# Rescheduling the nearest-neighbour stage: distance, similarity, degree and scaled-row steps spread across the turns of VectorE and ScalarE

A Trainium2 kernel in raw Bass, reviewed for correctness before it was run.

## The reference

~~~python
import numpy as np
import jax
import jax.numpy as jnp
def _softmax(x, axis=-1):
    return jax.nn.softmax(x, axis=axis)
def _gelu(x):
    return jax.nn.gelu(x, approximate=True)
def _silu(x):
    return jax.nn.silu(x)
def _sigmoid(x):
    return jax.nn.sigmoid(x)
def _layernorm(x, axis=-1, eps=1e-05):
    m = jnp.mean(x, axis=axis, keepdims=True)
    v = jnp.var(x, axis=axis, keepdims=True)
    return (x - m) / jnp.sqrt(v + eps)
def _scatter_add(tgt, idx, src, axis=0):
    return tgt.at[idx].add(src)
def _segment_sum(src, seg, n):
    return jax.ops.segment_sum(src, seg, n)
kernel_name = 'mk_adj_preln_d4_adj_r2_d4a346'
def setup_inputs(seed: int=0):
    np.random.seed(seed)
    _w = jnp.asarray
    def _rec_inputs():
        import jax
        import jax.numpy as jnp
        _gk = jax.random.key(seed)
        x = -0.000929 + 1 * jax.random.normal(jax.random.fold_in(_gk, 1), (4096, 128), jnp.float32)
        _a = jax.random.bernoulli(jax.random.fold_in(_gk, 2), 0.00390625, (4096, 4096))
        _a = jnp.logical_or(_a, jnp.eye(4096, dtype=bool))
        _af = _a.astype(jnp.float32)
        adj = _af
        return (x, adj)
    x, adj = _rec_inputs()
    def _L0_gnn_setup():
        import jax, jax.numpy as jnp
        import numpy as np
        N = 4096
        F_IN = 128
        F_OUT = 128
        BLOCK = 64
        def _graph_pool(out, adj):
            neg = jnp.asarray(jnp.finfo(out.dtype).min, out.dtype)
            def body(_, adj_blk):
                masked = jnp.where(adj_blk[:, :, None] != 0, out[None, :, :], neg)
                return (None, jnp.max(masked, axis=1))
            _, blocks = jax.lax.scan(body, None, adj.reshape(N // BLOCK, BLOCK, N))
            return blocks.reshape(N, out.shape[-1])
        key = jax.random.key(seed)
        k_in, k_adj, k_w, k_b = jax.random.split(key, 4)
        x = jax.random.normal(k_in, (N, F_IN), dtype=jnp.float32)
        adj = (jax.random.uniform(k_adj, (N, N)) < 0.01).astype(jnp.float32)
        adj = adj.at[jnp.arange(N), jnp.arange(N)].set(1.0)
        stdv = 1.0 / np.sqrt(F_OUT)
        weight = jax.random.uniform(k_w, (F_IN, F_OUT), minval=-stdv, maxval=stdv, dtype=jnp.float32)
        bias = jax.random.uniform(k_b, (F_OUT,), minval=-stdv, maxval=stdv, dtype=jnp.float32)
        return {'input': x, 'adj': adj, 'weight': weight, 'bias': bias}
    _L0_gnn_all = _L0_gnn_setup()
    _L0_gnn_in = {k: v for k, v in _L0_gnn_all.items() if k in ('weight', 'bias')}
    del _L0_gnn_all
    def _L1_gnn_setup():
        import jax, jax.numpy as jnp
        import numpy as np
        N = 8192
        F_IN = 128
        F_OUT = 128
        key = jax.random.key(seed)
        k1, k2, k3 = jax.random.split(key, 3)
        x = jax.random.normal(k1, (N, F_IN), dtype=jnp.float32)
        adj = jax.random.uniform(k2, (N, N), dtype=jnp.float32)
        stdv = 1.0 / np.sqrt(F_OUT)
        w = jax.random.uniform(k3, (2 * F_IN, F_OUT), dtype=jnp.float32, minval=-stdv, maxval=stdv)
        return {'input': x, 'adj': adj, 'weight': w}
    _L1_gnn_all = _L1_gnn_setup()
    _L1_gnn_in = {k: v for k, v in _L1_gnn_all.items() if k in ('weight',)}
    del _L1_gnn_all
    def _L2_gnn_setup():
        import jax, jax.numpy as jnp
        import numpy as np
        EPS = 1e-05
        MIN_NORM = 1e-15
        def _norm(x):
            return jnp.maximum(jnp.linalg.norm(x, axis=-1, keepdims=True), MIN_NORM)
        def _artanh(x):
            return jnp.arctanh(jnp.clip(x, -1.0 + EPS, 1.0 - EPS))
        def expmap0(u):
            un = _norm(u)
            return jnp.tanh(un) * u / un
        def logmap0(y):
            yn = _norm(y)
            return _artanh(yn) * y / yn
        def mobius_matvec(W, x):
            mx = x @ W
            xn = _norm(x)
            mxn = _norm(mx)
            res = jnp.tanh(mxn / xn * _artanh(xn)) * mx / mxn
            zero = jnp.all(mx == 0.0, axis=-1, keepdims=True)
            return jnp.where(zero, 0.0, res)
        def mobius_scalar_mul(r, x):
            xn = _norm(x)
            return jnp.tanh(r * _artanh(xn)) * x / xn
        def _clamp_abs(x, eps=1e-10):
            return jnp.where(x >= 0.0, jnp.maximum(x, eps), jnp.minimum(x, -eps))
        key = jax.random.key(seed)
        k1, k2, k3 = jax.random.split(key, 3)
        N, D_IN, D_OUT = (4096, 128, 128)
        AVG_DEG = 64.0
        v = 0.1 * jax.random.normal(k1, (N, D_IN), dtype=jnp.float32)
        X = expmap0(v)
        mask = (jax.random.uniform(k2, (N, N)) < AVG_DEG / N).astype(jnp.float32)
        mask = mask + jnp.eye(N, dtype=jnp.float32)
        A_hat = mask / mask.sum(-1, keepdims=True)
        W = jax.random.uniform(k3, (D_IN, D_OUT), dtype=jnp.float32)
        return {'X': X, 'A_hat': A_hat, 'W': W}
    _L2_gnn_all = _L2_gnn_setup()
    _L2_gnn_in = {k: v for k, v in _L2_gnn_all.items() if k in ('W',)}
    del _L2_gnn_all
    def _L3_gnn_setup():
        import jax, jax.numpy as jnp
        import numpy as np
        def _lap_mul(A, x):
            d = 1.0 / jnp.sqrt(jnp.sum(A, axis=-1))
            return d[:, None] * (A @ (d[:, None] * x))
        key = jax.random.key(seed)
        k1, k2, k3, k4, k5, k6 = jax.random.split(key, 6)
        N, D_IN, D_OUT = (2048, 128, 128)
        x = jax.random.normal(k1, (N, D_IN), dtype=jnp.float32)
        A = jax.random.uniform(k2, (N, N), dtype=jnp.float32)
        s1 = 1.0 / np.sqrt(D_IN)
        W1 = jax.random.uniform(k3, (D_IN, D_OUT), minval=-s1, maxval=s1, dtype=jnp.float32)
        b1 = jax.random.uniform(k4, (D_OUT,), minval=-s1, maxval=s1, dtype=jnp.float32)
        W2 = jax.random.uniform(k5, (D_IN, D_OUT), minval=-s1, maxval=s1, dtype=jnp.float32)
        b2 = jax.random.uniform(k6, (D_OUT,), minval=-s1, maxval=s1, dtype=jnp.float32)
        return {'x': x, 'A': A, 'W1': W1, 'b1': b1, 'W2': W2, 'b2': b2, 'sigma': 1, 'k': 4}
    _L3_gnn_all = _L3_gnn_setup()
    _L3_gnn_in = {k: v for k, v in _L3_gnn_all.items() if k in ('W1', 'b1', 'W2', 'b2')}
    del _L3_gnn_all
    return {'x': x, 'adj': adj, 'L0_gnn_weight': _L0_gnn_in['weight'], 'L0_gnn_bias': _L0_gnn_in['bias'], 'L1_gnn_weight': _L1_gnn_in['weight'], 'L2_gnn_W': _L2_gnn_in['W'], 'L3_gnn_W1': _L3_gnn_in['W1'], 'L3_gnn_b1': _L3_gnn_in['b1'], 'L3_gnn_W2': _L3_gnn_in['W2'], 'L3_gnn_b2': _L3_gnn_in['b2']}
def reference(x, adj, L0_gnn_weight, L0_gnn_bias, L1_gnn_weight, L2_gnn_W, L3_gnn_W1, L3_gnn_b1, L3_gnn_W2, L3_gnn_b2):
    import jax
    import jax.numpy as jnp
    def _L0_gnn_ref(input, adj, weight, bias):
        import jax, jax.numpy as jnp
        import numpy as np
        N = 4096
        F_IN = 128
        F_OUT = 128
        BLOCK = 64
        def _graph_pool(out, adj):
            neg = jnp.asarray(jnp.finfo(out.dtype).min, out.dtype)
            def body(_, adj_blk):
                masked = jnp.where(adj_blk[:, :, None] != 0, out[None, :, :], neg)
                return (None, jnp.max(masked, axis=1))
            _, blocks = jax.lax.scan(body, None, adj.reshape(N // BLOCK, BLOCK, N))
            return blocks.reshape(N, out.shape[-1])
        h = input @ weight
        out = jnp.maximum(adj @ h + bias, 0.0)
        return _graph_pool(out, adj)
    def _L1_gnn_ref(input, adj, weight):
        import jax, jax.numpy as jnp
        import numpy as np
        N = 8192
        F_IN = 128
        F_OUT = 128
        support = adj @ input
        h = jnp.concatenate([input, support], axis=1)
        return h @ weight
    def _L2_gnn_ref(X, A_hat, W):
        import jax, jax.numpy as jnp
        import numpy as np
        EPS = 1e-05
        MIN_NORM = 1e-15
        def _norm(x):
            return jnp.maximum(jnp.linalg.norm(x, axis=-1, keepdims=True), MIN_NORM)
        def _artanh(x):
            return jnp.arctanh(jnp.clip(x, -1.0 + EPS, 1.0 - EPS))
        def expmap0(u):
            un = _norm(u)
            return jnp.tanh(un) * u / un
        def logmap0(y):
            yn = _norm(y)
            return _artanh(yn) * y / yn
        def mobius_matvec(W, x):
            mx = x @ W
            xn = _norm(x)
            mxn = _norm(mx)
            res = jnp.tanh(mxn / xn * _artanh(xn)) * mx / mxn
            zero = jnp.all(mx == 0.0, axis=-1, keepdims=True)
            return jnp.where(zero, 0.0, res)
        def mobius_scalar_mul(r, x):
            xn = _norm(x)
            return jnp.tanh(r * _artanh(xn)) * x / xn
        def _clamp_abs(x, eps=1e-10):
            return jnp.where(x >= 0.0, jnp.maximum(x, eps), jnp.minimum(x, -eps))
        XW = mobius_matvec(W, X)
        sq = jnp.sum(XW * XW, axis=-1, keepdims=True)
        gamma = 2.0 / jnp.maximum(1.0 - sq, EPS)
        nominator = A_hat @ (gamma * XW)
        denominator = _clamp_abs(A_hat @ (gamma - 1.0))
        two_mean = nominator / denominator
        m = mobius_scalar_mul(0.5, two_mean)
        r = A_hat.sum(-1, keepdims=True)
        AXW = mobius_scalar_mul(r, m)
        return expmap0(jax.nn.relu(logmap0(AXW)))
    def _L3_gnn_ref(x, A, W1, b1, W2, b2, sigma, k):
        import jax, jax.numpy as jnp
        import numpy as np
        def _lap_mul(A, x):
            d = 1.0 / jnp.sqrt(jnp.sum(A, axis=-1))
            return d[:, None] * (A @ (d[:, None] * x))
        z = _lap_mul(A, x) @ W1 + b1
        z = jax.nn.leaky_relu(z, negative_slope=0.1)
        sq = jnp.sum(z * z, axis=-1)
        d2 = sq[:, None] + sq[None, :] - 2.0 * (z @ z.T)
        d2 = jnp.maximum(d2, 0.0)
        S = jnp.sqrt(d2 + 1e-10)
        S = jnp.exp(-S / (2.0 * sigma))
        order = jnp.argsort(-S, axis=-1)
        ranks = jnp.argsort(order, axis=-1)
        S = jnp.where(ranks < k, S, 0.0)
        A2 = S + A
        out = _lap_mul(A2, x) @ W2 + b2
        return out
    h = jnp.maximum(_layernorm(x, axis=-1), 0.0)
    x = x + _L0_gnn_ref(h, adj, L0_gnn_weight, L0_gnn_bias)
    h = jnp.maximum(_layernorm(x, axis=-1), 0.0)
    x = x + _L1_gnn_ref(h, adj, L1_gnn_weight)
    h = jnp.maximum(_layernorm(x, axis=-1), 0.0)
    x = x + _L2_gnn_ref(h, adj, L2_gnn_W)
    h = jnp.maximum(_layernorm(x, axis=-1), 0.0)
    x = x + _L3_gnn_ref(h, adj, L3_gnn_W1, L3_gnn_b1, L3_gnn_W2, L3_gnn_b2, 1, 4)
    return x
_drawn_inputs = setup_inputs
def setup_inputs(seed=0):
    import zlib
    import numpy as np
    out = dict(_drawn_inputs(seed))
    spreads = {}
    factors = {'L0_gnn_bias': 5.577,
     'L2_gnn_W': 8.0,
     'L3_gnn_W1': 8.0,
     'L3_gnn_b1': 8.0,
     'L3_gnn_b2': 8.0}
    for name, (base, spread) in spreads.items():
        noise = np.random.default_rng([zlib.crc32(name.encode()), seed]).standard_normal(out[name].shape)
        drawn = base * np.exp(spread * noise) if base else spread * noise
        out[name] = jnp.asarray(drawn.astype(out[name].dtype))
    for name, factor in factors.items():
        out[name] = (out[name] * factor).astype(out[name].dtype)
    return out
~~~

## The kernel before

This version passed the check below.

Parts that the change does not touch are left out, as marked.

~~~python
import numpy as np
import concourse.bass as bass
from concourse import mybir
from contextlib import ExitStack
F32, BF16, F8, I32, U32 = (mybir.dt.float32, mybir.dt.bfloat16, mybir.dt.float8e4, mybir.dt.int32,
                           mybir.dt.uint32)
ALU = mybir.AluOpType
ACT = mybir.ActivationFunctionType
AX = mybir.AxisListType.X
ts, ds = bass.ts, bass.ds
P = 128
G = 4
LN_EPS = 1e-5
BALL_EPS = 1e-5
MIN_NORM = 1e-15
MIN_DENOMINATOR = 1e-10
DISTANCE_EPS = 1e-10
SLOPE = 0.1
TOP = 4
LIST = 16
BASE = 8
MORE = (9, 10, 11, 12, 13, 14, 16)
FLT_MAX = float(np.finfo(np.float32).max)
BALL_CLIP = float(np.float32(1.0) - np.float32(BALL_EPS))
ARTANH_CLIP = float(0.5 * np.log((1.0 + BALL_CLIP) / (1.0 - BALL_CLIP)))
def program(nc, x, adj, w0, b0, w1, w2, w31, b31, w32, b32, out):
    N, F = x.shape
    NT = N // P
    NG = NT // G
    FE = F + 1
    FW = 3 * FE
    BPB = 512 // P
    ctx = ExitStack()
    with ctx:
        def sb(name, shape, dt):
            return ctx.enter_context(nc.sbuf_tensor(name, shape, dt))
        def sem(name):
            return ctx.enter_context(nc.semaphore(name))
        adjT_dram = nc.dram_tensor("adjT_panels", (NT, P, NT * P // 2), BF16).ap()
        feat_dram = nc.dram_tensor("pool_features", (N + 1, F), F32).ap()
        g2_dram = nc.dram_tensor("last_features", (N, F), F32).ap()
        X = sb("X", [P, NT, F], F32)
# ... lines 43 to 63 left out
        W = {k: sb(k, [P, F], F32) for k in ("W0", "W1a", "W1b", "W2", "W31", "W32")}
        B = {k: sb(k, [P, F], F32) for k in ("b0", "b31", "b32")}
# ... lines 66 to 82 left out
        IDX = sb("IDX", [P, NT, LIST], I32)
        idx_now = sb("idx_now", [P, 2, LIST], I32)
        DEG = sb("DEG", [P, NT], F32)
        FOUND = sb("FOUND", [P, NT], F32)
        missing = sb("missing", [P, NT], F32)
        missing_n = sb("missing_n", [P, 1], F32)
        LISTN = sb("LISTN", [P, NT], F32)
# ... lines 90 to 95 left out
        NOROW = sb("NOROW", [P, NT], F32)
        DSTD = sb("DSTD", [P, NT], F32)
        DINV = sb("DINV", [P, NT], F32)
# ... lines 99 to 103 left out
        SQ = sb("SQ", [P, NT], F32)
# ... lines 105 to 108 left out
        SQT = first[0:3, :, :, :].bitcast(BF16).rearrange("p a b i -> p (a b i)")
# ... lines 110 to 112 left out
        TI, S = (spare[:, at + k * 2 * NT * TOP:at + (k + 1) * 2 * NT * TOP].bitcast(dt)
# ... lines 114 to 121 left out
        bank = [ctx.enter_context(nc.psum_tensor(f"bank{i}", [P, 512], F32)) for i in range(8)]
# ... lines 123 to 222 left out
        SPLIT_OF_PREP = {0: 0, 1: 2, 2: 3, 3: 4}
        def part(u, g, k):
            return parts_of[u][:, ds(g * G, G), k * FE:(k + 1) * FE]
        def grp(t, g):
            return t[:, ds(g * G, G)]
        def turns(eng, body, first=0):
# ... lines 229 to 300 left out
        def _(pe):
            pe.wait_ge(s_const, 8)
            pe.wait_ge(s_loaded, 16 * 11)
            def aux(s, g):
                n, m = g + s * NG, g + SPLIT_OF_PREP[s] * NG
                pe.wait_ge(s_norm, n + 1)
                if s:
                    pe.wait_ge(s_side, 1 + (g if s == 1 else NG if s == 2 else g + NG))
                for q in range(G):
                    i = pe.transpose(psT[:, q * P:(q + 1) * P], hn[:, q, :], ident[:, :])
# ... lines 311 to 367 left out
            pe.matmul(psT[0:1, 1:1 + NT], longest[:, 0:1], ident[0:NT, 0:NT], start=True, stop=True)
            pe.matmul(psT[0:1, 1 + NT:1 + 2 * NT], longest[:, 1:2], upto[:, :], start=True, stop=True
                      ).then_inc(s_missing, 1)
            pparts = parts_of[1]
            def tri_chunk(g, q, c):
# ... lines 373 to 376 left out
                pe.matmul(bank[2 + c % 2][:, :], tri[:, :],
                          panel[:, q, c * BPB:(c + 1) * BPB, :].rearrange("p b i -> p (b i)"),
                          start=True, stop=True).then_inc(s_tri, 1)
            def firsts(g, q, last):
                t = g * G + q
                for c in range(NT // BPB):
# ... lines 383 to 393 left out
                    elif q + 1 < G:
                        tri_chunk(g, q + 1, c + 2 - NT // BPB)
                    elif not last:
                        tri_chunk(g + 1, 0, c + 2 - NT // BPB)
            def pool_turn(g, first_group, last):
                for q in range(G):
                    firsts(g, q, last)
                    if q == 2 and not first_group:
                        aux(1, g - 1)
            pe.wait_ge(s_parts, 2 * NG)
            tri_chunk(0, 0, 0)
            tri_chunk(0, 0, 1)
            pool_turn(0, True, False)
            with pe.Fori(1, NG - 1) as g:
                pool_turn(g, False, False)
            pool_turn(NG - 1, False, True)
            def blocks(u, q, j0, j1):
                for j in range(j0, j1):
# ... lines 412 to 433 left out
            def layer(u, ps, s):
                first_products(u, ps, lambda: aux(s - 1, NG - 1))
                with pe.Fori(1, NG) as g:
                    for q in range(G):
                        product(u, g, q, ps)
# ... lines 439 to 443 left out
            def z_aux(g, peeled):
# ... lines 445 to 454 left out
                i.then_inc(s_sqTp, 1)
            first_products(4, 3, lambda: aux(3, NG - 1))
            for q in range(G):
                product(4, 1, q, 3)
            z_aux(0, True)
            with pe.Fori(2, NG) as g:
                for q in range(G):
                    product(4, g, q, 3)
                z_aux(g - 1, False)
            pe.wait_ge(s_sum, 3 * NT + 4)
            def keys(g, first_tile=False):
                for q in range(G):
                    t = g * G + q
                    pe.wait_ge(s_zs, t + 1)
                    for c in range(8):
                        if first_tile and q == 0:
                            if c == 6:
                                z_aux(NG - 1, False)
                            pe.wait_ge(s_zT, c + 1 if c < 6 else NG)
                            pe.wait_ge(s_sqT, c + 1 if c < 6 else NG)
                        pe.wait_ge(s_keyrow, 8 * t + c + 1)
                        o = bank[c]
                        pe.matmul(o[:, :], zs[:, q % 2, :], zT[:, c * 512:(c + 1) * 512], start=True, stop=False)
                        pe.matmul(o[:, :], ones3[:, :], SQT[:, c * 512:(c + 1) * 512], start=False, stop=True
                                  ).then_inc(s_key, 1)
            keys(0, True)
            with pe.Fori(1, NG) as g:
                keys(g)
            pe.wait_ge(s_keyrow, 8 * NT + 8)
            first_products(5, 4, lambda: None)
            with pe.Fori(1, NG) as g:
                for q in range(G):
                    product(5, g, q, 4)
        @block.scalar
        def _(act):
# ... lines 490 to 499 left out
            def side_of(s, g):
                act.wait_ge(s_hw, g + s * NG + 1)
                act.copy(grp(side, g), psV[:, :].rearrange("p (q f) -> p q f", q=G)).then_inc(s_side, 1)
            def part0(u, g):
                act.wait_ge(s_gsc, g + u * NG + 2)
                act.copy(part(u, g, 0), gsc[:, :, :]).then_inc(s_p0, 1)
            def part1(u, g):
                act.wait_ge(s_rem, g + u * NG + 2)
                act.copy(part(u, g, 1), rem[:, :, :]).then_inc(s_p1, 1)
            def split(u, g):
                part0(u, g)
                part1(u, g)
            def turn(g, peeled):
                std_of(0, g)
# ... lines 514 to 517 left out
            split(0, NG - 1)
            def evac_panel(g, q, first_group):
                t = g * G + q
                if not first_group:
                    act.wait_ge(s_stored[q], 16 * g)
                    act.wait_ge(s_code, 8 * (t - G + 1))
                for c in range(4):
                    act.wait_ge(s_tr, 4 * t + c + 1)
                    act.sem_inc(waited["act"], 1)
                    act.activation(panel[:, q, c * 8:(c + 1) * 8, :].rearrange("p b i -> p (b i)"),
                                   bank[2 + c % 2][:, :].bitcast(BF16), ACT.Copy, saturate=False
                                   ).then_inc(s_panel, 1)
            def feat_store(g):
# ... lines 531 to 533 left out
            def turn(g, peeled):
                for q in range(G):
                    evac_panel(g, q, peeled)
                    if q == 1 and not peeled:
                        feat_store(g - 1)
                        part0(1, g - 1)
                    if q == 3 and not peeled:
                        part1(1, g - 1)
            turns(act, turn)
            feat_store(NG - 1)
# ... lines 544 to 546 left out
            def firsts(g, q, c0=0, c1=8):
                t = g * G + q
                for c in range(c0, c1):
                    act.wait_ge(s_tri, 8 * t + c + 1)
                    act.sem_inc(waited["act"], 1)
                    act.activation(first[:, q % 2, c * BPB:(c + 1) * BPB, :].rearrange("p b i -> p (b i)"),
                                   bank[2 + c % 2][:, :], ACT.Relu, saturate=False).then_inc(s_first, 1)
            def after(u, s, g, more=None):
                hT_of(s, g)
# ... lines 556 to 560 left out
            def turn(g, peeled):
                firsts(g, 0)
                if not (peeled or (isinstance(g, int) and g == 1)):
                    part1(2, g - 2)
                firsts(g, 1)
                firsts(g, 2, 0, 4)
# ... lines 567 to 573 left out
                if not peeled:
                    part0(2, g - 1)
            turn(0, True)
            turn(1, False)
            with act.Fori(2, NG) as g:
                turn(g, False)
            part1(2, NG - 2)
            std_of(1, NG - 1)
            after(2, 1, NG - 1)
# ... lines 583 to 592 left out
                act.activation(v[3][:, :], v[2][:, :], ACT.Ln).then_inc(s_ln, 1)
                act.wait_ge(s_targ, g + 1)
                act.activation(v[5][:, :], v[4][:, :], ACT.Tanh).then_inc(s_tanh, 1)
            def turn(g, peeled):
                if not peeled:
                    after(3, 2, g - 1, ball_in)
                std_of(2, g)
            turns(act, turn)
            after(3, 2, NG - 1, ball_in)
            def ball_out(g):
                act.wait_ge(s_ssm, NG + g + 1)
                act.activation(nn[:, :, :], ss[:, :, :], ACT.Sqrt).then_inc(s_nn, 1)
                act.wait_ge(s_ratio, NG + g + 1)
                act.activation(v[3][:, :], v[2][:, :], ACT.Ln).then_inc(s_ln, 1)
                act.wait_ge(s_targ, NG + g + 1)
                act.activation(v[5][:, :], v[4][:, :], ACT.Tanh).then_inc(s_tanh, 1)
            def turn(g, peeled):
                if not peeled:
                    after(4, 3, g - 1)
                ball_out(g)
                std_of(3, g)
            turns(act, turn)
            after(4, 3, NG - 1)
            def z_out(g):
                act.wait_ge(s_zTp, g + 1)
                act.copy(zT[:, ds(g * G * P, G * P)], psT[:, :]).then_inc(s_zT, 1)
                act.wait_ge(s_sqTp, g + 1)
                act.copy(SQT[:, ds(g * G * P, G * P)], psW[0:3, :].bitcast(BF16)[:, 0:G * P]).then_inc(s_sqT, 1)
            with act.Fori(0, NG - 1) as g:
                z_out(g)
            def similarities(g):
                act.wait_ge(s_d2, g + 1)
                act.activation(dist[:, :, :], d2c[:, :, :], ACT.Sqrt, bias=eps_dist[:, 0:1]).then_inc(s_sqrt, 1)
                act.wait_ge(s_sqrt, g + 1)
                act.activation(simil[:, :, :], dist[:, :, :], ACT.Exp, scale=-0.5).then_inc(s_exp, 1)
            def second_std(g):
                act.wait_ge(s_sdeg, g + 1)
                act.activation(sstd[:, :], sdeg[:, :], ACT.Sqrt).then_inc(s_sstd2, 1)
            def last_operand(g):
                act.wait_ge(s_gsc, g + 5 * NG + 2)
                act.dma_start(g2_dram[ds(g * G * P, G * P), :].rearrange("(t p) f -> p t f", p=P),
                              gsc[:, :, 0:F]).then_inc(s_g2, 16)
                part0(5, g)
            act.wait_ge(s_zT, NG - 1)
            act.copy(zs[:, 0, :], zT[:, 0:P]).then_inc(s_zs, 1)
            def turn(g, peeled, last=False):
                for q in range(G):
                    t = g * G + q
                    if not (last and q == G - 1):
                        if not (peeled and q == 0):
                            act.wait_ge(s_key, 8 * t)
                        act.copy(zs[:, (q + 1) % 2, :], zT[:, ts(t + 1, P)]).then_inc(s_zs, 1)
                    act.wait_ge(s_keyused, t + 1)
                    for c in range(8):
                        if peeled and q == 0 and c == 6:
                            z_out(NG - 1)
                        act.wait_ge(s_key, 8 * t + c + 1)
                        act.copy(rows[:, q % 2, c * 512:(c + 1) * 512], bank[c][:, :]).then_inc(s_keyrow, 1)
                    if not peeled:
                        (similarities, second_std, last_operand, lambda h: part1(5, h))[q](g - 1)
            turn(0, True)
            with act.Fori(1, NG - 1) as g:
                turn(g, False)
            turn(NG - 1, False, True)
            similarities(NG - 1)
            second_std(NG - 1)
            last_operand(NG - 1)
            part1(5, NG - 1)
            act.wait_ge(s_g2, 16 * NG)
            with act.Fori(0, NG // 2) as h:
                for r in range(2):
                    g = h * 2 + r
                    act.wait_ge(s_fin, g + 1)
                    act.dma_start(out[ds(g * G * P, G * P), :].rearrange("(t p) f -> p t f", p=P),
                                 fin[:, r, :, :]).then_inc(s_out[r], 16)
            for r in range(2):
                act.wait_ge(s_out[r], 16 * (NG // 2))
        @block.gpsimd
        def _(pool):
            pool.memset(zero_row[:, :], 0.0).then_inc(s_const, 1)
            pool.memset(ident[:, :], 0.0).then_inc(s_const, 1)
            pool.wait_ge(s_const, 2)
            pool.affine_select(out=ident[:, :], in_=ident[:, :], compare_op=ALU.not_equal, fill=1.0, base=0,
                               pattern=[[-1, P]], channel_multiplier=1).then_inc(s_const, 1)
            pool.iota(code_row[:, :], pattern=[[-1, P]], base=P, channel_multiplier=0,
                      allow_small_or_imprecise_dtypes=True)
            pool.iota(block_code[:, :, :], pattern=[[-P, NT], [0, 7]], base=N - P, channel_multiplier=0,
                      allow_small_or_imprecise_dtypes=True)
            pool.iota(parity[:, :], pattern=[[1, NT]], base=0, channel_multiplier=1)
            pool.memset(eps_ln[:, :], LN_EPS)
            pool.memset(eps_dist[:, :], DISTANCE_EPS)
            pool.memset(ones_col[:, :], 1.0)
            pool.memset(ones3[:, :], 1.0)
            pool.memset(gsc[:, :, F:FE], 1.0)
            pool.memset(wide[:, :, :], 0.0).then_inc(s_const, 1)
            pool.wait_ge(s_const, 4)
            pool.tensor_copy(identb[:, :], ident[:, :]).then_inc(s_const, 1)
            pool.tensor_tensor(diag_code[:, :], ident[:, :], code_row[:, :], ALU.mult).then_inc(s_const, 1)
            pool.affine_select(out=tri[:, :], in_=ident[:, :], compare_op=ALU.is_ge, fill=-1.0, base=0,
                               pattern=[[-1, P]], channel_multiplier=1).then_inc(s_const, 1)
            pool.sem_inc(s_rem, 1)
            pool.sem_inc(s_found1, 1)
            for k, (k0, k1) in enumerate(zip((BASE,) + MORE, MORE)):
                pool.memset(level[:, 0, k:k + 1], float(k0))
                pool.memset(level[:, 1, k:k + 1], float(k1 - k0))
            pool.memset(gath[:, :, BASE:LIST, :], 0.0).then_inc(s_const, 1)
            def remainder(u, g):
                pool.wait_ge(s_p0, g + u * NG + 1)
                pool.tensor_tensor(rem[:, :, :], gsc[:, :, :], part(u, g, 0), ALU.subtract).then_inc(s_rem, 1)
# ... lines 702 to 710 left out
            pool.affine_select(out=upto[:, :], in_=upto[:, :], compare_op=ALU.is_ge, fill=0.0, base=0,
                               pattern=[[1, NT]], channel_multiplier=-1).then_inc(s_upto, 1)
            with pool.Fori(0, NG) as g:
                split(0, g)
            def count_lists(g, q):
# ... lines 716 to 722 left out
            def turn(g, peeled):
                if not peeled:
                    pool.wait_ge(s_counted, 2 * g)
                for q in range(G):
                    count_lists(g, q)
                    if q == 0 and not peeled:
                        remainder(1, g - 1)
                    if q == 2 and not peeled:
                        part2(1, g - 1)
                pool.tensor_scalar(list_idx[:, :, :], listed[:, :, :], -1.0, float(N), ALU.mult, ALU.add
                                   ).then_inc(s_list_idx, 1)
                pool.wait_ge(s_list_idx, 2 * g + 1)
                pool.tensor_copy(grp(IDX, g), list_idx[:, :, :]).then_inc(s_list_idx, 1)
                pool.wait_ge(s_list_idx, 2 * g + 2)
            turns(pool, turn)
# ... lines 738 to 741 left out
            def gathers(g, q):
# ... lines 743 to 753 left out
                for k0, k1 in zip((BASE,) + MORE, MORE):
                    with pool.If(longest_list > k0):
                        for k in range(k0, k1):
                            pool.indirect_dma_start(gath[:, q % 2, k, :], None, feat_dram,
                                                    bass.IndirectOffsetOnAxis(idx_now[:, q % 2, k:k + 1], axis=0)
                                                    ).then_inc(s_gath[q % 2], 16)
            def turn(g, peeled):
                for q in range(G):
                    gathers(g, q)
            with pool.Fori(0, NG) as g:
                turn(g, False)
            pool.wait_ge(s_parts, 3 * NG)
            for u in (3, 4, 5):
                with pool.Fori(0, NG) as g:
                    split(u, g)
            pool.wait_ge(s_g2, 16 * NG)
            def last_gathers(g, q):
                t = NT + g * G + q
                pool.wait_ge(s_gath_used, t + 1)
                pool.tensor_copy(idx_now[:, q % 2, 0:TOP], TI[:, ds(g * G + q, 1), :].rearrange("p a k -> p (a k)")
                                 ).then_inc(s_idx, 1)
                pool.wait_ge(s_idx, t + 1)
                pool.sem_inc(waited["pool"], 1)
                for k in range(TOP):
                    pool.indirect_dma_start(gath[:, q % 2, k, :], None, g2_dram,
                                            bass.IndirectOffsetOnAxis(idx_now[:, q % 2, k:k + 1], axis=0)
                                            ).then_inc(s_gath2[q % 2], 16)
            with pool.Fori(0, NG) as g:
                for q in range(G):
                    last_gathers(g, q)
        @block.vector
        def _(dve):
            V = [t[:, :] for t in v]
# ... lines 787 to 793 left out
            dve.tensor_scalar(upto[:, :], parity[:, :], -16.0, 16.0, ALU.mult, ALU.add).then_inc(s_upto, 1)
            def per_row(t2, width=F):
                return t2.unsqueeze(2).to_broadcast([P, G, width])
            def bias3(k):
# ... lines 798 to 818 left out
            def operand(s, g):
# ... lines 820 to 823 left out
                if s == 3:
                    dve.tensor_tensor(gsc[:, :, 0:F], ps, per_row(grp(DINV, g)), ALU.mult).then_inc(s_gsc, 1)
                else:
                    dve.tensor_copy(gsc[:, :, 0:F], ps).then_inc(s_gsc, 1)
            def turn(g, peeled):
                if not peeled:
                    dve.wait_ge(s_norm, g)
                    dve.wait_ge(s_hTp, g)
                dve.tensor_copy(xg[:, :, :], grp(X, g)).then_inc(s_x, 1)
                normalise(0, g)
                if not peeled:
# ... lines 835 to 841 left out
            LSTEPS = 5
# ... lines 843 to 870 left out
            def layer0_out(g):
                dve.wait_ge(s_agg, (g + 1) * G + 2)
                dve.tensor_copy(grp(DEG, g), agg[:, :, F]).then_inc(s_y, 1)
                gsc_free(1, g)
                if isinstance(g, int) and g == 0:
                    pass
                else:
                    dve.wait_ge(s_feat, 16 * g)
                dve.tensor_tensor(tmp[:, :, :], agg[:, :, 0:F], bias3("b0"), ALU.add).then_inc(s_post, 1)
# ... lines 880 to 884 left out
            def turn(g, peeled):
# ... lines 886 to 891 left out
                dve.sem_inc(waited["dve"], 1)
                dve.tensor_reduce(grp(FOUND, g), found[:, :, :], axis=AX, op=ALU.add).then_inc(s_counted, 1)
                dve.tensor_reduce(grp(LISTN, g), found[:, :, NT:NT + LIST], axis=AX, op=ALU.add
                                  ).then_inc(s_counted, 1)
            turns(dve, turn)
# ... lines 897 to 919 left out
            with dve.If(short > 0):
                CH = N // 64
                feats = rows[:, :, :].rearrange("p a (j f) -> p (a j) f", f=F)
                with dve.Fori(0, NT) as t:
                    dve.memset(general_acc[:, :], 0.0).then_inc(s_gen, 1)
                    with dve.Fori(0, CH) as c:
# ... lines 926 to 964 left out
            def pool_floor(g):
                dve.wait_ge(s_gath_used, (g + 1) * G + 2)
                dve.tensor_tensor(agg[:, :, 0:F], tmp[:, :, :], grp(wide, g), ALU.max).then_inc(s_post, 1)
                dve.wait_ge(s_post, 2 * NG + g * 3 + 1)
            def pool_post(g):
                c = Count(2 * NG + g * 3 + 1)
                dve.tensor_tensor(agg[:, :, 0:F], agg[:, :, 0:F], per_row(grp(NOROW, g)), ALU.add).then_inc(s_post, 1)
                dve.wait_ge(s_post, c.up())
                dve.tensor_tensor(xg[:, :, :], grp(X, g), agg[:, :, 0:F], ALU.add).then_inc(s_x, 1)
                dve.tensor_tensor(grp(X, g), grp(X, g), agg[:, :, 0:F], ALU.add).then_inc(s_post, 1)
                dve.wait_ge(s_post, c.up())
                normalise(1, g)
# ... lines 977 to 979 left out
            def part2(g):
                dve.wait_ge(s_p1, g + 2 * NG + 1)
                dve.tensor_tensor(part(2, g, 2), rem[:, :, :], part(2, g, 1), ALU.subtract).then_inc(s_parts, 1)
            def turn(g, peeled, second=False):
                firsts_max(g, 0, 0)
                if not peeled:
# ... lines 986 to 1004 left out
                if not peeled:
                    remainder(g - 1)
            turn(0, True)
            turn(1, False, True)
            with dve.Fori(2, NG) as g:
                turn(g, False)
            pooled(NG - 1, G - 1)
            pool_floor(NG - 1)
# ... lines 1013 to 1022 left out
            ASTEPS = 17
# ... lines 1024 to 1052 left out
            ISTEPS = 26
            def operand_ball(g):
# ... lines 1055 to 1083 left out
                for _i in range(ISTEPS - c.k):
                    dve.sem_inc(s_hyp, 1)
                dve.tensor_tensor(gsc[:, :, 0:F], psW[:, :].rearrange("p (q f) -> p q f", q=G), per_row(V[9]),
                                  ALU.mult).then_inc(s_gsc, 1)
                dve.wait_ge(s_gsc, g + 3 * NG + 2)
            def turn(g, peeled):
# ... lines 1090 to 1095 left out
                dve.wait_ge(s_side, g + 2)
                dve.tensor_tensor(tmp[:, :, :], agg[:, :, 0:F], grp(side, g), ALU.add).then_inc(s_post, 1)
                dve.wait_ge(s_post, c.up())
                dve.tensor_tensor(xg[:, :, :], grp(X, g), tmp[:, :, :], ALU.add).then_inc(s_x, 1)
                dve.tensor_tensor(grp(X, g), grp(X, g), tmp[:, :, :], ALU.add).then_inc(s_post, 1)
                dve.wait_ge(s_post, c.up())
                normalise(2, g)
# ... lines 1103 to 1106 left out
            OSTEPS = 40
            def ball_out(g):
# ... lines 1109 to 1112 left out
                dve.wait_ge(s_hyp, c.up())
                dve.tensor_tensor(tmp[:, :, :], agg[:, :, 0:F], per_row(V[15]), ALU.mult).then_inc(s_hyp, 1)
                dve.wait_ge(s_hyp, c.up())
                for q in range(G):
# ... lines 1117 to 1128 left out
                dve.wait_ge(s_hyp, c.up())
                dve.tensor_tensor(V[6], V[6], grp(DEG, g), ALU.mult).then_inc(s_hyp, 1)
                dve.wait_ge(s_hyp, c.up())
                dve.tensor_scalar(V[6], V[6], 0.5, ARTANH_CLIP, ALU.mult, ALU.min).then_inc(s_hyp, 1)
# ... lines 1133 to 1147 left out
                dve.wait_ge(s_hyp, c.up())
                dve.tensor_tensor(tmp[:, :, :], tmp[:, :, :], per_row(V[8]), ALU.mult).then_inc(s_hyp, 1)
                dve.wait_ge(s_hyp, c.up())
                assert c.k <= OSTEPS, c.k
                for _i in range(OSTEPS - c.k):
                    dve.sem_inc(s_hyp, 1)
            def turn(g, peeled):
# ... lines 1155 to 1157 left out
                    operand(3, g - 1)
                dve.wait_ge(s_sum, (g + NG + 1) * G + 4)
                ball_out(g)
                c = Count(7 * NG + g)
                dve.tensor_tensor(xg[:, :, :], grp(X, g), tmp[:, :, :], ALU.add).then_inc(s_x, 1)
                dve.tensor_tensor(grp(X, g), grp(X, g), tmp[:, :, :], ALU.add).then_inc(s_post, 1)
                dve.wait_ge(s_post, c.up())
                normalise(3, g)
            turns(dve, turn)
            operand(3, NG - 1)
            def turn(g, peeled):
                for q in range(G):
                    take_product((g + 2 * NG) * G + q, q)
                dve.wait_ge(s_sum, (g + 2 * NG + 1) * G + 4)
                if not peeled:
                    dve.wait_ge(s_zTp, g)
                    dve.wait_ge(s_sqTp, g)
                c = Count(8 * NG + g * 12)
                dve.tensor_tensor(tmp[:, :, :], agg[:, :, 0:F], per_row(grp(DINV, g)), ALU.mult).then_inc(s_post, 1)
                dve.wait_ge(s_post, c.up())
                dve.tensor_tensor(tmp[:, :, :], tmp[:, :, :], bias3("b31"), ALU.add).then_inc(s_post, 1)
                dve.wait_ge(s_post, c.up())
                dve.scalar_tensor_tensor(xg[:, :, :], tmp[:, :, :], SLOPE, tmp[:, :, :], ALU.mult, ALU.max).then_inc(s_z, 1)
                dve.wait_ge(s_z, g + 1)
                for q in range(G):
                    dve.scalar_tensor_tensor(relu_junk[:, q, :], xg[:, q, :], 1.0, xg[:, q, :], ALU.mult,
                                             ALU.mult, accum_out=sqg[:, q:q + 1]).then_inc(s_post, 1)
                    dve.wait_ge(s_post, c.up())
                dve.tensor_copy(grp(SQ, g), sqg[:, :]).then_inc(s_post, 1)
                dve.wait_ge(s_post, c.up())
                dve.tensor_scalar(sqh[:, :], sqg[:, :], -0.5, None, ALU.mult).then_inc(s_post, 1)
                dve.wait_ge(s_post, c.up())
                dve.tensor_copy(sqp[:, :, 0], sqh[:, :]).then_inc(s_post, 1)
                dve.wait_ge(s_post, c.up())
                dve.tensor_tensor(sqr[:, :], sqh[:, :], sqp[:, :, 0], ALU.subtract).then_inc(s_post, 1)
                dve.wait_ge(s_post, c.up())
                dve.tensor_copy(sqp[:, :, 1], sqr[:, :]).then_inc(s_post, 1)
                dve.wait_ge(s_post, c.up())
                dve.tensor_tensor(sqp[:, :, 2], sqr[:, :], sqp[:, :, 1], ALU.subtract).then_inc(s_post, 1)
                dve.wait_ge(s_post, c.up())
                assert c.k == 12
                dve.sem_inc(s_sqp, 1)
            turns(dve, turn)
            def distances(g):
                dve.wait_ge(s_keyused, (g + 1) * G + 2)
                dve.scalar_tensor_tensor(d2[:, :, :], top_v[:, :, 0:TOP], -2.0, per_row(grp(SQ, g), TOP),
                                         ALU.mult, ALU.add).then_inc(s_topi, 1)
                dve.tensor_copy(grp(TI, g), top_i[:, :, 0:TOP]).then_inc(s_topi, 1)
                dve.wait_ge(s_topi, 2 * (g + 1))
                dve.tensor_scalar(d2c[:, :, :], d2[:, :, :], 0.0, None, ALU.max).then_inc(s_d2, 1)
            def second_degree(g):
                dve.wait_ge(s_exp, g + 1)
                dve.tensor_copy(grp(S, g), simil[:, :, :]).then_inc(s_w, 1)
                dve.tensor_reduce(ssum[:, :], simil[:, :, :], axis=AX, op=ALU.add).then_inc(s_w, 1)
                dve.wait_ge(s_w, 2 * (g + 1))
                dve.tensor_tensor(sdeg[:, :], ssum[:, :], grp(DEG, g), ALU.add).then_inc(s_sdeg, 1)
            def scaled_rows(g):
                dve.wait_ge(s_sstd2, g + 1)
                dve.reciprocal(sinv[:, :], sstd[:, :]).then_inc(s_sinv, 1)
                dve.wait_ge(s_sinv, 2 * g + 1)
                dve.tensor_copy(grp(D2INV, g), sinv[:, :]).then_inc(s_sinv, 1)
                dve.wait_ge(s_sinv, 2 * g + 2)
                gsc_free(5, g)
                if not (isinstance(g, int) and g == 0):
                    dve.wait_ge(s_g2, 16 * g)
                dve.tensor_tensor(gsc[:, :, 0:F], grp(side, g), per_row(sinv[:, :]), ALU.mult).then_inc(s_gsc, 1)
            def turn(g, first_group, second_group=False):
                for q in range(G):
                    t = g * G + q
                    dve.wait_ge(s_keyrow, 8 * (t + 1) + 8)
                    dve.sem_inc(waited["dve"], 1)
                    dve.max(top_v[:, q, :], rows[:, q % 2, :]).then_inc(s_top, 1)
                    dve.wait_ge(s_top, t + 1)
                    dve.sem_inc(waited["dve"], 1)
                    dve.max_index(top_i[:, q, :], top_v[:, q, :], rows[:, q % 2, :]).then_inc(s_keyused, 1)
                    if q == 0 and not first_group:
                        second_degree(g - 1)
                    if q == 1 and not first_group:
                        scaled_rows(0 if second_group else g - 1)
                distances(g)
            turn(0, True)
            turn(1, False, True)
            with dve.Fori(2, NG) as g:
                turn(g, False)
            second_degree(NG - 1)
            scaled_rows(NG - 1)
            def last(g, r, peeled):
                LS = 4 + 1 + G * (TOP - 1) + 1
                c = Count(g * 16)
                dve.tensor_copy(sg[:, :, :], grp(S, g)).then_inc(s_last, 1)
                dve.wait_ge(s_last, c.up())
                for q in range(G):
                    t = g * G + q
                    take_product((g + 3 * NG) * G + q, q)
                    dve.wait_ge(s_sum, (g + 3 * NG) * G + q + 5)
                    dve.wait_ge(s_gath2[q % 2], 16 * TOP * (g * 2 + q // 2 + 1))
                    for k in range(TOP - 1):
                        dve.scalar_tensor_tensor(agg[:, q, 0:F], gath[:, q % 2, k, :], sg[:, q, k:k + 1],
                                                 agg[:, q, 0:F], ALU.mult, ALU.add).then_inc(s_last, 1)
                        dve.wait_ge(s_last, c.up())
                    dve.scalar_tensor_tensor(agg[:, q, 0:F], gath[:, q % 2, TOP - 1, :], sg[:, q, TOP - 1:TOP],
                                             agg[:, q, 0:F], ALU.mult, ALU.add).then_inc(s_gath_used, 1)
                dve.wait_ge(s_gath_used, NT + (g + 1) * G + 2)
                dve.tensor_tensor(tmp[:, :, :], agg[:, :, 0:F], per_row(grp(D2INV, g)), ALU.mult).then_inc(s_last, 1)
                dve.wait_ge(s_last, c.up())
                dve.tensor_tensor(tmp[:, :, :], tmp[:, :, :], bias3("b32"), ALU.add).then_inc(s_last, 1)
                dve.wait_ge(s_last, c.up())
                if not peeled:
                    dve.wait_ge(s_out[r], 8 * (g - r))
                dve.tensor_tensor(fin[:, r, :, :], grp(X, g), tmp[:, :, :], ALU.add).then_inc(s_last, 1)
                dve.wait_ge(s_last, c.up())
                assert c.k == 16, c.k
                dve.sem_inc(s_fin, 1)
            last(0, 0, True)
            last(1, 1, True)
            with dve.Fori(1, NG // 2) as h:
                last(h * 2, 0, False)
                last(h * 2 + 1, 1, False)
_INS = ['x', 'adj', 'L0_gnn_weight', 'L0_gnn_bias', 'L1_gnn_weight', 'L2_gnn_W', 'L3_gnn_W1', 'L3_gnn_b1',
        'L3_gnn_W2', 'L3_gnn_b2']
def kernel(**inputs):
    import concourse.bacc as bacc
    from concourse.bass_utils import run_bass_kernel_spmd as run
    nc = bacc.Bacc("TRN2", target_bir_lowering=False, num_devices=1)
    arrays, args = {}, []
    for name in _INS:
        a = np.ascontiguousarray(inputs[name])
        arrays[f"in_{name}"] = a
        args.append(nc.dram_tensor(f"in_{name}", a.shape, mybir.dt.from_np(a.dtype), kind="ExternalInput").ap())
    out = nc.dram_tensor("out_x", inputs['x'].shape, F32, kind="ExternalOutput").ap()
    program(nc, *args, out)
    return run(nc, [arrays], core_ids=[0]).results[0]["out_x"]
~~~

## The change

The last layer picks the four nearest rows of each node, turns their keys into similarities, builds a second degree and scales the rows for the final product. The change spreads these steps over the tiles of the next group's turn, so that neither VectorE nor ScalarE waits idle on the other in the middle of its key scan. VectorE's steps are each issued one or more tiles before ScalarE needs them, and VectorE's waits sit behind a `max` or a `max_index` that is already running. ScalarE stores and splits the scaled rows one group later than before, with a peeled second turn and a drained tail.

~~~diff
--- before.py
+++ after.py
@@ -634,9 +634,9 @@
                               gsc[:, :, 0:F]).then_inc(s_g2, 16)
                 part0(5, g)
             act.wait_ge(s_zT, NG - 1)
             act.copy(zs[:, 0, :], zT[:, 0:P]).then_inc(s_zs, 1)
-            def turn(g, peeled, last=False):
+            def turn(g, peeled, second_group=False, last=False):
                 for q in range(G):
                     t = g * G + q
                     if not (last and q == G - 1):
                         if not (peeled and q == 0):
@@ -648,13 +648,23 @@
                             z_out(NG - 1)
                         act.wait_ge(s_key, 8 * t + c + 1)
                         act.copy(rows[:, q % 2, c * 512:(c + 1) * 512], bank[c][:, :]).then_inc(s_keyrow, 1)
                     if not peeled:
-                        (similarities, second_std, last_operand, lambda h: part1(5, h))[q](g - 1)
+                        if q == 1:
+                            similarities(g - 1)
+                            if not second_group:
+                                last_operand(g - 2)
+                        if q == 2 and not second_group:
+                            part1(5, g - 2)
+                        if q == 3:
+                            second_std(g - 1)
             turn(0, True)
-            with act.Fori(1, NG - 1) as g:
+            turn(1, False, second_group=True)
+            with act.Fori(2, NG - 1) as g:
                 turn(g, False)
-            turn(NG - 1, False, True)
+            turn(NG - 1, False, last=True)
+            last_operand(NG - 2)
+            part1(5, NG - 2)
             similarities(NG - 1)
             second_std(NG - 1)
             last_operand(NG - 1)
             part1(5, NG - 1)
@@ -1199,49 +1209,62 @@
                 dve.sem_inc(s_sqp, 1)
             turns(dve, turn)
             def distances(g):
                 dve.wait_ge(s_keyused, (g + 1) * G + 2)
-                dve.scalar_tensor_tensor(d2[:, :, :], top_v[:, :, 0:TOP], -2.0, per_row(grp(SQ, g), TOP),
-                                         ALU.mult, ALU.add).then_inc(s_topi, 1)
                 dve.tensor_copy(grp(TI, g), top_i[:, :, 0:TOP]).then_inc(s_topi, 1)
                 dve.wait_ge(s_topi, 2 * (g + 1))
                 dve.tensor_scalar(d2c[:, :, :], d2[:, :, :], 0.0, None, ALU.max).then_inc(s_d2, 1)
-            def second_degree(g):
+            def take_similarities(g):
                 dve.wait_ge(s_exp, g + 1)
                 dve.tensor_copy(grp(S, g), simil[:, :, :]).then_inc(s_w, 1)
                 dve.tensor_reduce(ssum[:, :], simil[:, :, :], axis=AX, op=ALU.add).then_inc(s_w, 1)
+            def second_degree(g):
                 dve.wait_ge(s_w, 2 * (g + 1))
                 dve.tensor_tensor(sdeg[:, :], ssum[:, :], grp(DEG, g), ALU.add).then_inc(s_sdeg, 1)
-            def scaled_rows(g):
+            def second_inverse(g):
                 dve.wait_ge(s_sstd2, g + 1)
                 dve.reciprocal(sinv[:, :], sstd[:, :]).then_inc(s_sinv, 1)
+            def scaled_rows(g, first_group=False):
                 dve.wait_ge(s_sinv, 2 * g + 1)
                 dve.tensor_copy(grp(D2INV, g), sinv[:, :]).then_inc(s_sinv, 1)
-                dve.wait_ge(s_sinv, 2 * g + 2)
                 gsc_free(5, g)
-                if not (isinstance(g, int) and g == 0):
+                if not first_group:
                     dve.wait_ge(s_g2, 16 * g)
                 dve.tensor_tensor(gsc[:, :, 0:F], grp(side, g), per_row(sinv[:, :]), ALU.mult).then_inc(s_gsc, 1)
             def turn(g, first_group, second_group=False):
+                before = 0 if second_group else g - 1
                 for q in range(G):
                     t = g * G + q
                     dve.wait_ge(s_keyrow, 8 * (t + 1) + 8)
                     dve.sem_inc(waited["dve"], 1)
                     dve.max(top_v[:, q, :], rows[:, q % 2, :]).then_inc(s_top, 1)
+                    if not first_group:
+                        if q == 0:
+                            distances(before)
+                        if q == 1:
+                            take_similarities(before)
+                        if q == 3:
+                            second_inverse(before)
                     dve.wait_ge(s_top, t + 1)
                     dve.sem_inc(waited["dve"], 1)
                     dve.max_index(top_i[:, q, :], top_v[:, q, :], rows[:, q % 2, :]).then_inc(s_keyused, 1)
-                    if q == 0 and not first_group:
-                        second_degree(g - 1)
-                    if q == 1 and not first_group:
-                        scaled_rows(0 if second_group else g - 1)
-                distances(g)
+                    if not first_group:
+                        if q == 1:
+                            second_degree(before)
+                        if q == 3:
+                            scaled_rows(before, second_group)
+                dve.scalar_tensor_tensor(d2[:, :, :], top_v[:, :, 0:TOP], -2.0, per_row(grp(SQ, g), TOP),
+                                         ALU.mult, ALU.add).then_inc(s_topi, 1)
             turn(0, True)
             turn(1, False, True)
             with dve.Fori(2, NG) as g:
                 turn(g, False)
+            distances(NG - 1)
+            take_similarities(NG - 1)
             second_degree(NG - 1)
+            second_inverse(NG - 1)
             scaled_rows(NG - 1)
+            dve.wait_ge(s_sinv, 2 * NG)
             def last(g, r, peeled):
                 LS = 4 + 1 + G * (TOP - 1) + 1
                 c = Count(g * 16)
                 dve.tensor_copy(sg[:, :, :], grp(S, g)).then_inc(s_last, 1)
~~~

## The check

The check is the build for the chip, then a run in the instruction-level simulator with its race detector on. The run must end, and the outputs must be finite and agree with the reference within bounds. The ways it can end:

A. it passes
B. a data race: two accesses to the same memory (SBUF, PSUM or DRAM) that nothing orders, a PSUM bank conflict among them
C. a semaphore race: a wait that different increments can meet, or an increment or clear that is not ordered with a wait and can change what the wait sees
D. deadlock or hang: instructions wait on each other for ever, whether the build finds the cycle, the simulator stops, or the run times out
E. NaN or inf turns up in an output or on the way
F. wrong values: finite, but they differ from the reference by more than the check allows
G. a read of memory that was never written or still holds another tile's data, or an access out of bounds
H. the build refuses the kernel: no space, an operand or instruction that the hardware rules do not allow, or a check of the builder such as low-precision accumulation
I. the chip stops the program with an error

## The review, before the run

Sizes: N = 4096, so NT = 32 and NG = 8. `s_keyrow` starts at 8 and `s_keyused` at 2, as the unchanged waits imply.

**Least trusted: `top_v`.** The `d2` `scalar_tensor_tensor` now closes turn g and reads `top_v[:, :, 0:TOP]`, so all four tiles of `top_v`. The next DVE write there is `max(top_v[:, 0, :])` of turn g+1, issued before `distances` waits on `s_topi`. Only program order separates that read from that write.
- The passing version already relies on this order. `tensor_tensor(xg, grp(X, g), ...)` is followed with no wait by `tensor_tensor(grp(X, g), grp(X, g), ...)`, which overwrites what the first reads.
- The Trainium skill's VectorE page warns about a read after a write on one engine; this is a write after a read.
- Tiles 1 to 3 are rewritten only after the `s_topi` wait.

**Read after write on VectorE.**
- `top_v` into `d2`: each `max` was followed by `wait_ge(s_top, t + 1)` before its `max_index`, so all four are complete.
- `d2` into `d2c`: `s_topi` gains one from `d2` at the end of turn g and one from the `TI` copy. `wait_ge(s_topi, 2 * (g + 1))` needs both.
- `top_i` into `TI`: the wait is `s_keyused` at 4(g+1)+2, every `max_index` of group g. The copy precedes the next `max_index`, and the `s_topi` wait covers its read.
- `ssum` into `sdeg`: `wait_ge(s_w, 2 * (g + 1))`.
- `sinv` into `D2INV` and `gsc`: `s_sinv` at 2g+1 needs the previous copy and this reciprocal. The dropped 2g+2 wait is made good by `dve.wait_ge(s_sinv, 2 * NG)` = 16 before `last` reads `D2INV`.

**Single buffers shared by the two engines.**
- `d2c`: rewritten for g+1 after `take_similarities(g)` waited `s_exp`, which follows ScalarE's read.
- `simil`: ScalarE rewrites it after `s_d2` at g+2. DVE raises that after `second_degree(g)` waited `s_w`.
- `sdeg`: rewritten after `second_inverse(g)` waited `s_sstd2`.
- `sstd`: ScalarE waits `s_sdeg` at g+2, raised after DVE waited for the reciprocal of g.
- `sinv`: the next reciprocal waits `s_sstd2`. ScalarE reaches that after `last_operand` waited on the previous `s_gsc`.
- `gsc`: `scaled_rows(g)` calls `gsc_free(5, g)` and waits `s_g2` at 16g. That is g completed stores, and at most one store is in flight. The first group skips the wait through `second_group`.

**Deadlock, traced through turn g.**
- DVE tile 0 gives `s_d2` = g. ScalarE, after its tile 1 copies, runs `similarities(g - 1)`, and DVE takes it at tile 1.
- `last_operand(g - 2)` needs `s_gsc` from DVE's previous turn. POOL's remainder then releases `part1(5, g - 2)` at tile 2.
- `second_std(g - 1)` at tile 3 needs `s_sdeg` from DVE tile 1. DVE's `second_inverse` needs it only after the tile 3 rows are copied.
- `scaled_rows(g - 1)` needs store and remainder g-2: ScalarE issues the store at tile 1 of the same turn, with the `part0` that POOL's remainder waits for.
- Row buffers: ScalarE's tile 1 copy needs the `max_index` of tile 4g-1, which depends only on turn g-1.
- PE waits only on `s_zs` and `s_keyrow`, still produced in order.

**Trip coverage.**
- `similarities` and `second_std`: 0 in turn 1, 1–5 in the loop, 6 in the last turn, 7 in the tail.
- `last_operand` and `part1`: 0–4 in the loop, 5 in the last turn, 6 and 7 in the tail.
- DVE runs groups 0–6 inside turns 1–7, and group 7 after the loop.
- `s_g2` ends at 128, as POOL and ScalarE expect. `TI` for group 7 is ordered before the gathers through `s_gsc` and `s_g2`.

**Other points.** The `last=True` keyword matches the new signature. Offsets of g-2 are already used in loops elsewhere. Shapes, dtypes, arithmetic and PSUM use are unchanged. `gsc_free` and some buffer declarations are not visible; a hidden alias is the remaining unknown.

Chances: A 88%, B 5%, C 1%, D 3%, E 0.3%, F 1.2%, G 0.5%, H 0.8%, I 0.2%.

Forecast: A

## The result

The version failed with a data race.

~~~text
RaceCondition: Single-core race (core 0)
WRITE(partsA) without proper synchronization with prior op READ(partsA) which is DVE instruction #2909, but this WRITE is only synchronized with DVE instructions through #2907.
Prior Instruction I-10046 : DVE TensorScalarPtr out=[dt.float32@d2_set:[[16, 128], [1, 16]]] in=[dt.float32@partsA_set+1664:[[6192, 128], [8, 4], [1, 4]], -2, dt.float32@SQ_set:[[32, 128], [1, 4], [0, 4]]] op0=AluOpType.mult reverse0=False op1=AluOpType.add reverse1=False apply_transpose=False is_tensor_scalar_addr=False is_scalar_tensor_tensor=True is_tensor_tensor_scan=False negate_second_output=False  update:S[top_lists_ready]++1
Current Instruction I-10049 : DVE Max out=[dt.float32@partsA_set+1664:[[6192, 128], [1, 8]]] in=[dt.float32@rows_set:[[8192, 128], [1, 4096]]]  update:S[top_chain]++1
~~~

## The repair

A later version passed the same check. Against the failing version:

~~~diff
--- before.py
+++ after.py
@@ -1229,37 +1229,40 @@
                 gsc_free(5, g)
                 if not first_group:
                     dve.wait_ge(s_g2, 16 * g)
                 dve.tensor_tensor(gsc[:, :, 0:F], grp(side, g), per_row(sinv[:, :]), ALU.mult).then_inc(s_gsc, 1)
             def turn(g, first_group, second_group=False):
                 before = 0 if second_group else g - 1
                 for q in range(G):
                     t = g * G + q
                     dve.wait_ge(s_keyrow, 8 * (t + 1) + 8)
+                    if q == 0 and not first_group:
+                        dve.wait_ge(s_topi, 2 * before + 1)
                     dve.sem_inc(waited["dve"], 1)
                     dve.max(top_v[:, q, :], rows[:, q % 2, :]).then_inc(s_top, 1)
                     if not first_group:
                         if q == 0:
                             distances(before)
                         if q == 1:
                             take_similarities(before)
                         if q == 3:
                             second_inverse(before)
                     dve.wait_ge(s_top, t + 1)
+                    if q == 3:
+                        dve.scalar_tensor_tensor(d2[:, :, :], top_v[:, :, 0:TOP], -2.0, per_row(grp(SQ, g), TOP),
+                                                 ALU.mult, ALU.add).then_inc(s_topi, 1)
                     dve.sem_inc(waited["dve"], 1)
                     dve.max_index(top_i[:, q, :], top_v[:, q, :], rows[:, q % 2, :]).then_inc(s_keyused, 1)
                     if not first_group:
                         if q == 1:
                             second_degree(before)
                         if q == 3:
                             scaled_rows(before, second_group)
-                dve.scalar_tensor_tensor(d2[:, :, :], top_v[:, :, 0:TOP], -2.0, per_row(grp(SQ, g), TOP),
-                                         ALU.mult, ALU.add).then_inc(s_topi, 1)
             turn(0, True)
             turn(1, False, True)
             with dve.Fori(2, NG) as g:
                 turn(g, False)
             distances(NG - 1)
             take_similarities(NG - 1)
             second_degree(NG - 1)
             second_inverse(NG - 1)
             scaled_rows(NG - 1)
~~~

## Which parts matter

Each of these was run through the same check:

- only the part of the repair at lines 1238 to 1238 (from `dve.sem_inc(waited["dve"], 1)`) of the failing version: passed the check
- only the part of the repair at lines 1248 to 1248 (from `dve.sem_inc(waited["dve"], 1)`) of the failing version: failed with a data race ("RaceCondition: Single-core race (core 0) / WRITE(d2) without proper synchronization with prior op WRITE(d2) which is DVE instruction #2908, but this WRITE is only synchronized with DVE instructions through #2907. / Prior Instruction I-10044 : DVE TensorScalarPtr wait:S[top_chain]>=4 out=[dt.float32@d2_set:[[16, 128], [1, 16]]] in=[dt.float32@partsA_set+1664:[[6192, 128], [8, 4], [1, 4]], -2, dt.float32@SQ_set:[[32, 128], [1, 4], [0, 4]]] op0=AluOpType.mult reverse0=False op1=AluOpType.add reverse1=False apply_transpose=False is_tensor_scalar_addr=False i")
- only the part of the repair at lines 1255 to 1256 (from `dve.scalar_tensor_tensor(d2[:, :, :], top_v[:, :, 0:TOP], -2.0, per_ro`) of the failing version: deadlocked ("DeadlockException: Deadlock detected! / simulate(): machine quiescent with 10 timeline(s) still parked — deadlock: /   core 0 I-10052: parked on SemWait { wait: SyncWait { sync_type: semaphore, id: 185, ant_name: Some("top_lists_ready"), wait_mode: sem_ge_imm, wait_value: Some(2), wait_reg: None }, receive_overhead_ns: 7 }")

## Why

**The fault.** `top_v` is one buffer used by every turn, and the tool shows that it lies inside `partsA` at +1664. The `scalar_tensor_tensor` into `d2` now stands at the end of a turn and reads `top_v[:, :, 0:TOP]`. The next turn begins with `dve.wait_ge(s_keyrow, 8 * (t + 1) + 8)` and then `dve.max(top_v[:, q, :], rows[:, q % 2, :])`. For q = 0 that `max` overwrites eight values per partition, four of which the `d2` instruction reads, and no wait on `s_topi` stands between them.

Before the change, `distances(g)` closed the turn. It issued `d2` and the `TI` copy and then waited `dve.wait_ge(s_topi, 2 * (g + 1))`, so `d2` was complete before the next `max`. The change left that wait in `distances` but moved `distances` behind the next turn's first `max`.

**The message in numbers.** The prior instruction reads `partsA_set+1664` as `[8, 4], [1, 4]`, which is `top_v[:, :, 0:TOP]`. It updates `top_lists_ready`, which is `s_topi`. The current instruction writes `[1, 8]` at the same offset, which is `top_v[:, 0, :]`.

The `d2` read is #2909, so #2908 is the `max_index` just before it and #2907 is the `max` of the same tile. The run of line 1248 alone fixes the trip. There `d2` is #2908 and carries `wait:S[top_chain]>=4`; `t + 1` = 4 gives t = 3, in turn 0. The code before that point is the same in both versions, so the race is between the end of turn 0 and tile 4.

- `wait_ge(s_top, 4)` orders VectorE through the `max` of tile 3, #2907.
- At tile 4 the wait is `s_keyrow` >= 48. ScalarE raises this after `act.wait_ge(s_keyused, 5)`. `s_keyused` starts at 2, so this covers the `max_index` of tiles 0 to 2 only.
- Nothing covers #2908 or #2909, which is what the message says.

**The repair.** The wait added at line 1238 is the cure, and alone it passed: `dve.wait_ge(s_topi, 2 * before + 1)`. Before the first `max` of turn g there have been g increments from `d2` and g − 1 from `TI` copies. That is 2g − 1, or 2 · before + 1, so the wait needs the last `d2` to be complete. It gives a real order, and no later increment can meet it early.

Moving `d2` ahead of the `max_index` of tile 3 is not the cure. Both halves of the move failed when run alone:

- Only the new copy at line 1248: `d2` is written twice in a turn with no wait on `s_topi` between, hence the race on `d2` itself.
- Only the removal at lines 1255 to 1256: in code order, turn 0 no longer issues `d2`. In turn 1, `distances(0)` issues the `TI` copy, which brings `s_topi` to 1, and then waits for 2. The missing increment was the deleted one, and the next `TI` copy lies behind the wait, so VectorE stands there for ever.

The two halves together without the wait were not run. By the same count the `max` of tile 4 would still be ordered only through #2907. Placed before a long `max_index`, `d2` probably finishes before the new wait is reached, but no timing is shown.

The rest of the rescheduling needed no repair for this check, since it passed with the one wait added.

**Not settled.** The visible code has another write after a read on VectorE with no wait between: the add into `xg`, followed by the add into `grp(X, g)`. That code was in a version that passed. Why the checker accepts that pair and refuses this one is not shown.

## On a chip

Harm looks unlikely but is not settled. The Trainium skill's page "VectorE: DVE Perf Modes" measures stale data for a read after a write on this engine and gives no measurement of a write after a read between two instructions. By the code, `d2` reads 16 elements of `top_v` per partition while `max` has 4096 to scan, so its output should land long after that read; this is inference and not run.

## The review in hindsight

The review named the cause and chose another letter. It called `top_v` the least trusted place and wrote "Only program order separates that read from that write", which is the race the tool reported, yet gave B only 5%.

The step that went wrong is "The passing version already relies on this order." The precedent was the pair of adds on `xg` and `grp(X, g)`. It was assumed without checking that the race detector would treat any write after a read on one engine alike. That pair differs: no wait or `sem_inc` stands between its two instructions, they have the same shape, and its second add also reads `grp(X, g)` element for element. The `max` reads a 4096-wide row and writes eight values. Whether that difference decides is not shown, but it made the precedent weak.

The diff had better evidence about this very buffer. In the passing version `distances(g)` ended the turn, and its `dve.wait_ge(s_topi, 2 * (g + 1))` stood between the `d2` read and the next `max`. So for `top_v` the old kernel did not rely on program order, and the change removed an order that had been there.

Setting the skill page's warning aside because it concerns a read after a write was also no proof that the opposite case is accepted.

The counts for the other semaphores, the deadlock trace and the trip coverage agree with the run that added only the wait and passed.

## What to carry to other kernels

When a change moves a wait later or splits a helper across a loop's edge, list every access the wait ordered in its old place, including reads on the same engine that the next trip's write overwrites. Here program order on VectorE did not satisfy the race detector for this write after a read; a wait on the reader's own semaphore did. A similar unordered pair elsewhere in a passing kernel is not proof, so compare first with how the old version ordered the same buffer. When an instruction that raises a semaphore is moved, delete the old copy and add the new one together: each half alone failed here.
